# A change to a kernel

A Trainium2 kernel in Tile for eight cores. Each change is traced through the code before it is run; then its result is given, and at the end why.

## The reference

~~~python
import numpy as np
import jax
import jax.numpy as jnp
def _softmax(x, axis=-1):
    return jax.nn.softmax(x, axis=axis)
def _gelu(x):
    return jax.nn.gelu(x, approximate=True)
def _silu(x):
    return jax.nn.silu(x)
def _sigmoid(x):
    return jax.nn.sigmoid(x)
def _layernorm(x, axis=-1, eps=1e-05):
    m = jnp.mean(x, axis=axis, keepdims=True)
    v = jnp.var(x, axis=axis, keepdims=True)
    return (x - m) / jnp.sqrt(v + eps)
def _scatter_add(tgt, idx, src, axis=0):
    return tgt.at[idx].add(src)
def _segment_sum(src, seg, n):
    return jax.ops.segment_sum(src, seg, n)
kernel_name = 'mk_xattn_seq_d1_seqx_r4_0fcf36'
def setup_float32(seed: int=0):
    np.random.seed(seed)
    _w = jnp.asarray
    def _rec_inputs():
        import jax
        import jax.numpy as jnp
        _rk = jax.random.key(0)
        x = -0.0002928 + 1 * jax.random.normal(jax.random.fold_in(_rk, 1), (16, 256, 512), jnp.float32)
        _lenS = 256 - jax.random.randint(jax.random.fold_in(_rk, 7), (16,), 0, max(1, 256 // 4) + 1, jnp.int32)
        _lenS2 = 256 - jax.random.randint(jax.random.fold_in(_rk, 8), (16,), 0, max(1, 256 // 4) + 1, jnp.int32)
        _ctx_2048P = jax.random.normal(jax.random.fold_in(_rk, 11), (16, 16, 512), jnp.float32)
        _ctx_2048c = jax.random.dirichlet(jax.random.fold_in(_rk, 511), 0.3 * jnp.ones((16,), jnp.float32), (16, 256))
        _ctx_2048t = jnp.einsum('bsk,bkd->bsd', _ctx_2048c, _ctx_2048P)
        _ctx_2048t = _ctx_2048t * jax.lax.rsqrt(jnp.mean(jnp.square(_ctx_2048t)) + 1e-12) * 0.953939
        ctx_2048 = -1.39393e-06 + 0.999914 * (_ctx_2048t + 0.3 * jax.random.normal(jax.random.fold_in(_rk, 611), (16, 256, 512), jnp.float32))
        return (x, ctx_2048)
    x, ctx_2048 = _rec_inputs()
    def _L0_xattn_setup():
        import math
        import jax, jax.numpy as jnp
        import numpy as np
        C = 256
        H = 16
        DH = C // H
        EPS = 1e-05
        def pos_enc(c, T, dtype):
            pos = jnp.arange(T, dtype=jnp.float32)[:, None]
            div = jnp.exp(jnp.arange(0, c, 2, dtype=jnp.float32) * (-math.log(10000.0) / c))
            ang = pos * div
            pe = jnp.zeros((T, c), dtype=jnp.float32)
            pe = pe.at[:, 0::2].set(jnp.sin(ang)).at[:, 1::2].set(jnp.cos(ang))
            return pe.T.astype(dtype)
        def layer_norm(x, g, b):
            mu = jnp.mean(x, axis=-1, keepdims=True)
            var = jnp.mean(jnp.square(x - mu), axis=-1, keepdims=True)
            return (x - mu) * jax.lax.rsqrt(var + EPS) * g + b
        key = jax.random.key(0)
        ks = jax.random.split(key, 16)
        s = 1.0 / math.sqrt(C)
        inp = {'zt_prev': jax.random.normal(ks[0], (2, C, 512), jnp.float32), 'za': jax.random.normal(ks[1], (2, C, 512), jnp.float32), 'Wq': jax.random.normal(ks[2], (C, C), jnp.float32) * s, 'Wk': jax.random.normal(ks[3], (C, C), jnp.float32) * s, 'Wv': jax.random.normal(ks[4], (C, C), jnp.float32) * s, 'Wo': jax.random.normal(ks[5], (C, C), jnp.float32) * s, 'ln_q_g': jnp.ones((C,), jnp.float32), 'ln_q_b': jnp.zeros((C,), jnp.float32), 'ln_kv_g': jnp.ones((C,), jnp.float32), 'ln_kv_b': jnp.zeros((C,), jnp.float32), 'ffn_ln_g': jnp.ones((C,), jnp.float32), 'ffn_ln_b': jnp.zeros((C,), jnp.float32), 'W1': jax.random.normal(ks[6], (C, 2 * C), jnp.float32) * s, 'b1': jnp.zeros((2 * C,), jnp.float32), 'W2': jax.random.normal(ks[7], (2 * C, C), jnp.float32) * (1.0 / math.sqrt(2 * C)), 'b2': jnp.zeros((C,), jnp.float32)}
        return inp
    _L0_xattn_all = _L0_xattn_setup()
    _L0_xattn_in = {k: v for k, v in _L0_xattn_all.items() if k in ('Wq', 'Wk', 'Wv', 'Wo', 'ln_q_g', 'ln_q_b', 'ln_kv_g', 'ln_kv_b', 'ffn_ln_g', 'ffn_ln_b', 'W1', 'b1', 'W2', 'b2')}
    del _L0_xattn_all
    return {'x': x, 'ctx_2048': ctx_2048, 'L0_xattn_Wq': _L0_xattn_in['Wq'], 'L0_xattn_Wk': _L0_xattn_in['Wk'], 'L0_xattn_Wv': _L0_xattn_in['Wv'], 'L0_xattn_Wo': _L0_xattn_in['Wo'], 'L0_xattn_ln_q_g': _L0_xattn_in['ln_q_g'], 'L0_xattn_ln_q_b': _L0_xattn_in['ln_q_b'], 'L0_xattn_ln_kv_g': _L0_xattn_in['ln_kv_g'], 'L0_xattn_ln_kv_b': _L0_xattn_in['ln_kv_b'], 'L0_xattn_ffn_ln_g': _L0_xattn_in['ffn_ln_g'], 'L0_xattn_ffn_ln_b': _L0_xattn_in['ffn_ln_b'], 'L0_xattn_W1': _L0_xattn_in['W1'], 'L0_xattn_b1': _L0_xattn_in['b1'], 'L0_xattn_W2': _L0_xattn_in['W2'], 'L0_xattn_b2': _L0_xattn_in['b2']}
def reference_float32(x, ctx_2048, L0_xattn_Wq, L0_xattn_Wk, L0_xattn_Wv, L0_xattn_Wo, L0_xattn_ln_q_g, L0_xattn_ln_q_b, L0_xattn_ln_kv_g, L0_xattn_ln_kv_b, L0_xattn_ffn_ln_g, L0_xattn_ffn_ln_b, L0_xattn_W1, L0_xattn_b1, L0_xattn_W2, L0_xattn_b2):
    import jax
    import jax.numpy as jnp
    def _L0_xattn_ref(zt_prev, za, Wq, Wk, Wv, Wo, ln_q_g, ln_q_b, ln_kv_g, ln_kv_b, ffn_ln_g, ffn_ln_b, W1, b1, W2, b2):
        import math
        import jax, jax.numpy as jnp
        import numpy as np
        C = 256
        H = 16
        DH = C // H
        EPS = 1e-05
        def pos_enc(c, T, dtype):
            pos = jnp.arange(T, dtype=jnp.float32)[:, None]
            div = jnp.exp(jnp.arange(0, c, 2, dtype=jnp.float32) * (-math.log(10000.0) / c))
            ang = pos * div
            pe = jnp.zeros((T, c), dtype=jnp.float32)
            pe = pe.at[:, 0::2].set(jnp.sin(ang)).at[:, 1::2].set(jnp.cos(ang))
            return pe.T.astype(dtype)
        def layer_norm(x, g, b):
            mu = jnp.mean(x, axis=-1, keepdims=True)
            var = jnp.mean(jnp.square(x - mu), axis=-1, keepdims=True)
            return (x - mu) * jax.lax.rsqrt(var + EPS) * g + b
        B, _, Tq = zt_prev.shape
        Tk = za.shape[-1]
        q = jnp.transpose(zt_prev + pos_enc(C, Tq, zt_prev.dtype)[None], (0, 2, 1))
        kv = jnp.transpose(za + pos_enc(C, Tk, za.dtype)[None], (0, 2, 1))
        q = layer_norm(q, ln_q_g, ln_q_b)
        kv = layer_norm(kv, ln_kv_g, ln_kv_b)
        def split(x):
            Bt, T, _ = x.shape
            return jnp.transpose(x.reshape(Bt, T, H, DH), (0, 2, 1, 3))
        Q = split(q @ Wq)
        K = split(kv @ Wk)
        V = split(kv @ Wv)
        attn = jnp.einsum('bhqd,bhkd->bhqk', Q, K) / math.sqrt(DH)
        ctx = jnp.einsum('bhqk,bhkd->bhqd', jax.nn.softmax(attn, axis=-1), V)
        ctx = jnp.transpose(ctx, (0, 2, 1, 3)).reshape(B, Tq, C)
        y = ctx @ Wo
        r = y + q
        h = layer_norm(r, ffn_ln_g, ffn_ln_b)
        h = jax.nn.gelu(h @ W1 + b1, approximate=False) @ W2 + b2
        out = h + r
        return jnp.transpose(out, (0, 2, 1))
    x = _L0_xattn_ref(x, ctx_2048, L0_xattn_Wq, L0_xattn_Wk, L0_xattn_Wv, L0_xattn_Wo, L0_xattn_ln_q_g, L0_xattn_ln_q_b, L0_xattn_ln_kv_g, L0_xattn_ln_kv_b, L0_xattn_ffn_ln_g, L0_xattn_ffn_ln_b, L0_xattn_W1, L0_xattn_b1, L0_xattn_W2, L0_xattn_b2)
    return x
_drawn_inputs = setup_float32
def setup_float32(seed=0):
    import zlib
    import numpy as np
    out = dict(_drawn_inputs(seed))
    spreads = {'L0_xattn_ln_q_g': (1.0, 0.2),
     'L0_xattn_ln_q_b': (0.0, 0.1),
     'L0_xattn_ln_kv_g': (1.0, 0.2),
     'L0_xattn_ln_kv_b': (0.0, 0.1),
     'L0_xattn_ffn_ln_g': (1.0, 0.2),
     'L0_xattn_ffn_ln_b': (0.0, 0.1),
     'L0_xattn_b1': (0.0, 0.1),
     'L0_xattn_b2': (0.0, 0.1)}
    factors = {}
    for name, (base, spread) in spreads.items():
        noise = np.random.default_rng([zlib.crc32(name.encode()), seed]).standard_normal(out[name].shape)
        drawn = base * np.exp(spread * noise) if base else spread * noise
        out[name] = jnp.asarray(drawn.astype(out[name].dtype))
    for name, factor in factors.items():
        out[name] = (out[name] * factor).astype(out[name].dtype)
    return out
def setup_inputs():
    return {k: jnp.asarray(v).astype(jnp.bfloat16) for k, v in setup_float32(0).items()}
def reference(**inputs):
    out = reference_float32(**{k: v.astype(jnp.float32) for k, v in inputs.items()})
    return jax.tree.map(lambda v: v.astype(jnp.bfloat16), out)
~~~

## The kernel

This version passes the check below. Parts that the changes do not touch are left out, as marked.

~~~python
import math
import numpy as np
import ml_dtypes
import concourse.bass as bass
import concourse.tile as tile
from concourse import mybir
from concourse.libnrt import get_dma_mask_from_physical, logical_to_physical_core_id
BF = mybir.dt.bfloat16
F32 = mybir.dt.float32
I32 = mybir.dt.int32
ALU = mybir.AluOpType
ACT = mybir.ActivationFunctionType
AX = mybir.AxisListType
ET = mybir.EngineType
C, T, H, DH, NB = 256, 512, 16, 16, 2
EPS = 1e-5
SAFE_QK2 = 57600.0
SPEC = 8
def input_shard_spec():
    ax = ("core_a", "core_b", "hbm")
    return {"x": (ax, None, None), "ctx_2048": (ax, None, None)}
def _consts():
# ... lines 23 to 34 left out
    small = np.concatenate([ident, mean, ones, blk], axis=1)
    return pe.astype(ml_dtypes.bfloat16), small.astype(ml_dtypes.bfloat16), np.concatenate([blk, ident[:, 64:68], ident[:, 0:4]], axis=1).astype(np.float32)
def kernel(tc: tile.TileContext, ins: dict, outs: list) -> None:
    nc = tc.nc
    W = {k.replace("L0_xattn_", ""): v for k, v in ins.items()}
# ... lines 40 to 44 left out
    with ExitStack() as es:
        pool = lambda name, bufs, **k: es.enter_context(tc.tile_pool(name=name, bufs=bufs, **k))
        cst = pool("cst", 1)
        wk = pool("wk", 2)
        pp = pool("pp", 10)
        psS = pool("psS", 3, space=bass.MemoryType.PSUM)
        psV = pool("psV", 1, space=bass.MemoryType.PSUM)
        psM = pool("psM", 1, space=bass.MemoryType.PSUM)
        pieces = [(0, 0, T), (1, 0, 256), (1, 256, 128), (1, 384, 128)]
        land = [cst.tile([128, 8, 2 * n], BF, name=f"land{i}") for i, (_, _, n) in enumerate(pieces)]
        cc = es.enter_context(
            tc.collective(replica_groups=[list(range(8))], shared_outs=[l[:] for l in land], sems=4)
        )
        es.enter_context(tc.manual_schedule(engines={ET.Activation, ET.DVE, ET.PE, ET.Pool}))
        mm = nc.tensor.matmul
        V, G, A = nc.vector, nc.gpsimd, nc.scalar
        xr = [cst.tile([128, 2, T], BF, name=f"xr{b}") for b in range(NB)]
        cr = [cst.tile([128, 2, T], BF, name=f"cr{b}") for b in range(NB)]
        pe = cst.tile([128, 2, T], BF, name="pe")
        small = cst.tile([128, 392], BF, name="small")
        mask = cst.tile([128, 16], F32, name="mask")
        wqkv = cst.tile([128, 2, 3, C], BF, name="wqkv")
# ... lines 67 to 69 left out
        def ldv(eng, n):
            k = 4 if n == "b1" else 2
            vec[n] = cst.tile([128, k], BF, name="v_" + n)
            eng.dma_start(out=vec[n][:], in_=W[n].rearrange("(k p) -> p k", p=128))
        for k in range(2):
            nc.sync.dma_start(out=xr[0][:, k], in_=view(x_d, 0)[:, k])
            A.dma_start(out=pe[:, k], in_=pe_d[:, k * T : k * T + T])
        nc.sync.dma_start(out=small[:], in_=small_d[:])
        nc.sync.dma_start(out=cr[0][:], in_=view(c_d, 0))
        A.preload_act_table_set("natural_log_exp_and_others")
        ldw(nc.sync, 0, "Wq")
        ldw(nc.sync, 1, "Wk")
        for n in ("ln_q_g", "ln_kv_g", "ln_q_b"):
            ldv(G, n)
        G.dma_start(out=mask[:], in_=mask_d[:])
        ldw(nc.sync, 2, "Wv")
        nc.sync.dma_start(out=cr[1][:], in_=view(c_d, 1))
        nc.sync.dma_start(out=xr[1][:], in_=view(x_d, 1))
        wo = cst.tile([128, 2, C], BF, name="wo")
        w1 = cst.tile([128, 2, 2 * C], BF, name="w1")
        w2 = cst.tile([128, 4, C], BF, name="w2")
        ident, meanm, ones, blk = (small[:, 0:128], small[:, 128:256], small[:, 256:384], small[:, 384:392])
        QM = [cst.tile([128, H, T], BF, name=f"QM{b}") for b in range(NB)]
        KA = [[cst.tile([128, T], BF, name=f"KA{b}{e}") for e in range(2)] for b in range(NB)]
        KB = [[cst.tile([128, T], BF, name=f"KB{b}{e}") for e in range(2)] for b in range(NB)]
        VA = [cst.tile([128, 4, H, 17], BF, name=f"VA{b}") for b in range(NB)]
        neghalf = cst.tile([128, 4], F32, name="neghalf")
        zero = cst.tile([128, T], BF, name="zero")
# ... lines 98 to 102 left out
        for e in range(2):
            V.memset(KB[0][e][0:64, :], 1.0)
        zb = lambda n: zero[:].unsqueeze(1).to_broadcast([128, n, T])
        nc.sync.dma_start(out=QM[0][:, 8:16, :], in_=zb(8))
        def misc(shape, dt=F32, big=False):
            if big:
                return psS.tile(shape, dt, name="S")
            return psM.tile(shape, dt, name="M")
        wc = cst.tile([128, 2, 3, C], BF, name="wc")
        w1c = cst.tile([128, 2, 2 * C], BF, name="w1c")
        bq = cst.tile([128, 2], F32, name="bq")
        b1f = cst.tile([128, 4], F32, name="b1f")
        b2f = cst.tile([128, 2], F32, name="b2f")
        gf = cst.tile([128, 2], F32, name="gf")
        bqf = cst.tile([128, 2], F32, name="bqf")
        bvc = cst.tile([128, 2], BF, name="bvc")
        gkf = cst.tile([128, 2], F32, name="gkf")
        def matvec(ps, w, v, n):
            for m in range(n):
                for k in range(2):
                    mm(ps[:, m : m + 1], w[:, k, m * 128 : m * 128 + 128], v[:, k : k + 1], start=k == 0, stop=k == 1)
        def prep_w1():
            wg = wk.tile([128, 2, 2 * C], BF, name="qraw", bufs=1)
            for k in range(2):
                V.tensor_scalar(wg[:, k, :], w1[:, k], vec["ffn_ln_g"][:, k : k + 1], None, ALU.mult)
            yield
            ps = misc([128, T])
            for k in range(2):
                mm(ps[:], meanm, wg[:, k, :], start=k == 0, stop=k == 1)
            for k in range(2):
                V.tensor_tensor(w1c[:, k], wg[:, k, :], ps[:], ALU.subtract)
            yield
        def prep_bias():
            ps = misc([128, 8])
            matvec(ps[:, 0:2], wqkv[:, :, 2, :], vec["ln_kv_b"], 2)
            matvec(ps[:, 2:6], w1, vec["ffn_ln_b"], 4)
            V.tensor_copy(bvc[:], ps[:, 0:2])
            V.tensor_tensor(b1f[:], ps[:, 2:6], vec["b1"][:], ALU.add)
            V.tensor_copy(b2f[:], vec["b2"][:])
            yield
            ps = misc([128, 2])
            matvec(ps, wo, bvc, 2)
            V.tensor_tensor(bqf[:], ps[:], vec["ln_q_b"][:], ALU.add)
            yield
        def stat_mm(ps, xp, sq, n):
            for i, src in enumerate((xp, sq)):
                for t in range(n // 128):
                    for k in range(2):
                        mm(ps[:, i, t : t + 1], src[:, k, t * 128 : t * 128 + 128], meanm[:, 0:1], start=k == 0, stop=k == 1)
        def rstd_steps(ps, n, res, act=False):
            nt = n // 128
            st = wk.tile([128, 2, 4], F32, name="st", bufs=4)
            rs = wk.tile([128, 4], F32, name="rs", bufs=4)
# ... lines 156 to 158 left out
            nm2 = wk.tile([128, 4], F32, name="nm2")
            V.scalar_tensor_tensor(nm2[:, :nt], st[:, 0, :nt], -1.0, st[:, 0, :nt], ALU.mult, ALU.mult)
            yield
            ve = wk.tile([128, 4], F32, name="ve")
            V.scalar_tensor_tensor(ve[:, :nt], st[:, 1, :nt], EPS, nm2[:, :nt], ALU.add, ALU.add)
            if act:
                ln = wk.tile([128, 4], F32, name="ln")
# ... lines 166 to 170 left out
        def rstd(ps, n):
            res = []
            for _ in rstd_steps(ps, n, res):
                pass
            return res
        def diag(col, n):
            dg = wk.tile([128, T], BF, name="dg")
            for t in range(n // 128):
                V.tensor_scalar(dg[:, t * 128 : t * 128 + 128], ident, col[:, t : t + 1], None, ALU.mult)
            return dg
        def proj(ps, i, e, src):
            for k in range(2):
                mm(ps, wc[:, k, i, e * 128 : e * 128 + 128], src[:, k, :], start=k == 0, stop=k == 1)
        rq = [cst.tile([128, 2, T], BF, name=f"rq{b}") for b in range(NB)]
        bcs = [cst.tile([128, 3, T], BF, name=f"bcs{b}") for b in range(NB)]
        qcs = [cst.tile([128, 2, T], BF, name=f"qc{b}") for b in range(NB)]
        cp = [cst.tile([128, 2, T], BF, name=f"cp{b}") for b in range(NB)]
        xp = [cst.tile([128, 2, T], BF, name=f"xp{b}") for b in range(NB)]
        flag = [cst.tile([1, 1], I32, name=f"flag{b}") for b in range(NB)]
        st_x, rs_x, rs_c = {}, {}, {}
        def k_done(b, e):
            G.tensor_copy(KB[b][e][64:128, :], KA[b][e][64:128, :])
        def q_mask(b, e, qt, j, E=V):
            E.tensor_scalar(QM[b][:, 8 * e + j, :], qt, bq[:, e : e + 1], mask[:, j : j + 1], ALU.add, ALU.mult)
        def q_done(b, e, qt, js):
            V.tensor_scalar(qcs[b][:, e, :], qt, bq[:, e : e + 1], None, ALU.add)
            for j in js:
                nc.sync.dma_start(out=QM[b][16 * j : 16 * j + 16, 8 * e + j, :], in_=qcs[b][16 * j : 16 * j + 16, e, :])
        def job_k(b, e):
            ps = misc([128, T])
            proj(ps[:], 1, e, cp[b])
            V.tensor_tensor(KA[b][e][:], ps[:], bcs[b][:, 0, :], ALU.mult)
            k_done(b, e)
        def job_q(b, e):
            ps = misc([128, T])
            proj(ps[:], 0, e, xp[b])
            qt = wk.tile([128, T], BF, name="qt")
            V.tensor_tensor(qt[:], ps[:], bcs[b][:, 1, :], ALU.mult)
            q_done(b, e, qt[:], range(8))
        def job_v(b, tt):
            ps = misc([128, 2, C]) if b or tt else psV.tile([128, 2, C], F32, name="pv")
            for t in range(2):
                kt = tt * 2 + t
                for k in range(2):
                    mm(ps[:, t, :], cp[b][:, k, kt * 128 : kt * 128 + 128], wc[:, k, 2, :], start=k == 0, stop=k == 1)
            for t in range(2):
                kt = tt * 2 + t
                V.tensor_scalar(
                    VA[b][:, kt, :, 0:16], ps[:, t, :].rearrange("p (h d) -> p h d", h=H), rs_c[b][:, kt : kt + 1], None, ALU.mult
                )
        def job_bc(b, i, col):
            dg = diag(col, T)
            yield
            ps = misc([128, T])
            mm(ps[:], ones, dg[:], start=True, stop=True)
            V.tensor_copy(bcs[b][:, i, :], ps[:])
            yield
        def job_mr(b):
            mr = wk.tile([128, 4], F32, name="mr")
            V.tensor_tensor(mr[:], st_x[b][:, 0, :], rs_x[b][:], ALU.mult)
            yield from job_bc(b, 2, mr)
        def job_res(b):
            for k in range(2):
                G.tensor_tensor(rq[b][:, k, :], xp[b][:, k, :], bcs[b][:, 1, :], ALU.mult)
                G.tensor_tensor(rq[b][:, k, :], rq[b][:, k, :], bcs[b][:, 2, :], ALU.subtract)
            yield
            yield
            yield
            yield
            yield
            for k in range(2):
                V.tensor_scalar(rq[b][:, k, :], rq[b][:, k, :], gf[:, k : k + 1], bqf[:, k : k + 1], ALU.mult, ALU.add)
            yield
        sqq = {}
        def job_sq(b):
            sqq[b] = wk.tile([128, 2, 2, T], BF, name="sqq", bufs=1)
            for e in range(2):
                (V if b + e else G).tensor_tensor(sqq[b][:, 1, e], KA[b][e][:], KA[b][e][:], ALU.mult)
            V.tensor_tensor(sqq[b][:, 0], qcs[b][:], qcs[b][:], ALU.mult)
        def job_check(b):
# ... lines 251 to 255 left out
            mx = wk.tile([128, 2], BF, name="mx")
# ... lines 257 to 261 left out
            m2 = wk.tile([1, 2], F32, name="m2")
            V.tensor_reduce(m2[:], ps[:], AX.X, ALU.max)
            pr = wk.tile([1, 1], F32, name="pr")
# ... lines 265 to 267 left out
        sq = [wk.tile([128, 2, T], BF, name="sq") for _ in range(2)]
        wg = wk.tile([128, 2, 3, C], BF, name="wg0", bufs=1)
        pa = psS.tile([128, 2, T], F32, name="S")
        pb = psS.tile([128, 2, T], F32, name="S")
        pc = psS.tile([128, 2, T], F32, name="S")
        qraw = wk.tile([128, 2, T], BF, name="qraw", bufs=1)
        kraw = wk.tile([128, 2, T], BF, name="kraw", bufs=1)
        def wgain(i, k, g, E):
            E.tensor_scalar(wg[:, k, i, :], wqkv[:, k, i, :], g[:, k : k + 1], None, ALU.mult)
        def wcentre(i, ps, part, ks=(0, 1)):
            for k in ks:
                if part == 0:
                    mm(ps, meanm, wg[:, k, i, :], start=k == 0, stop=k == 1)
                else:
                    V.tensor_tensor(wc[:, k, i, :], wg[:, k, i, :], ps, ALU.subtract)
        pw = psV.tile([128, T], F32, name="pv")
        def warm(n):
            for _ in range(n):
                mm(pw[:], zero[:, 0:128], zero[:], start=True, stop=True)
        def diag2(dg, col, on):
            for t, E in on:
                o = dg[:, t * 128 : t * 128 + 128]
                if E is A:
                    A.activation(o, ident, ACT.Copy, scale=col[:, t : t + 1])
                else:
                    E.tensor_scalar(o, ident, col[:, t : t + 1], None, ALU.mult)
        def warm2(n):
            for _ in range(n):
                mm(pc[:, 1, :], zero[:, 0:128], zero[:], start=True, stop=True)
# ... lines 297 to 304 left out
        stx = psM.tile([128, 2, 4], F32, name="M")
# ... lines 306 to 319 left out
        dgx = wk.tile([128, T], BF, name="dg")
        diag2(dgx, rs_x[0], ((0, G), (1, G), (2, A), (3, A)))
        wcentre(0, pa[:, 0, 0:C], 0)
        stc = psV.tile([128, 2, 4], F32, name="pv")
        stat_mm(stc, cp[0], sq[1], T)
        wcentre(1, pb[:, 0, 0:C], 0)
        psb = psM.tile([128, 2], F32, name="M")
# ... lines 327 to 339 left out
        dgc = wk.tile([128, T], BF, name="dg")
# ... lines 341 to 345 left out
        pk1 = psM.tile([128, T], F32, name="M")
        proj(pk1[:], 1, 1, cp[0])
        pq1 = psV.tile([128, T], F32, name="pv")
        proj(pq1[:], 0, 1, xp[0])
        qt0 = wk.tile([128, T], BF, name="qt")
# ... lines 351 to 363 left out
        def ksel(b, h):
            return (KA if h % 8 < 4 else KB)[b][h // 8]
        def fill(b):
            for e in range(2):
                V.memset(KA[b][e][64:96, :], 1.0)
            for g in range(4):
                row = 64 if g % 2 == 0 else 0
                mt = wk.tile([128, 4, 128], BF, name="mt", bufs=1)
                V.memset(mt[:], 0.0)
                for t in range(4):
                    for j in range(4):
                        ps = psM.tile([128, T], F32, name="M")
                        mm(ps[:], QM[b][:, 4 * g + j, t * 128 : t * 128 + 128], ksel(b, 4 * g)[:], start=True, stop=True)
                        V.tensor_reduce(mt[:, t, row + j : row + j + 1], ps[:], AX.X, ALU.max, negate=True)
                ps = psM.tile([128, T], F32, name="M")
                for t in range(4):
                    mm(ps[:, t * 128 : t * 128 + 128], mt[:, t], ident, start=True, stop=True)
                for j in range(4):
                    col = 8 + 4 * (g % 2) + j
                    V.scalar_tensor_tensor(QM[b][:, 4 * g + j, :], ps[:], mask[:, col : col + 1], QM[b][:, 4 * g + j, :],
                                           ALU.mult, ALU.add)
        def guard(b, engines):
            val = nc.values_load(flag[b][0:1, 0:1], engines=engines, min_val=0, max_val=1,
                                 skip_runtime_bounds_check_because="a comparison writes 0 or 1")
            return tc.If(val != 0)
        ctx = [cst.tile([128, n // 128, C], BF, name=f"ctx{i}") for i, (_, _, n) in enumerate(pieces)]
        class Unit:
            def __init__(self, piece, pair, kk):
                self.b, self.q0, self.nq = pieces[piece]
                self.piece, self.pair, self.kk = piece, pair, kk
                self.kpb = T // self.nq if self.nq in (128, 256) else 1
                self.ctx = ctx[piece]
            def first(self):
                return self.pair % 2 == 0 and self.kk == 0
            def tiles(self):
                for jj in range(2):
                    for m in range(self.kpb):
                        yield jj, 2 * self.pair + jj, self.kk * self.kpb + m, m * self.nq
            def qk(self, S=None):
                self.S = S if S is not None else psS.tile([128, 2, T], F32, name="S")
                for jj, h, kt, o in self.tiles():
                    mm(self.S[:, jj, o : o + self.nq], ksel(self.b, h)[:, kt * 128 : kt * 128 + 128],
                       QM[self.b][:, h, self.q0 : self.q0 + self.nq], start=True, stop=True)
            def ex(self, again=False):
                n = self.nq * self.kpb
                if not again:
                    self.P = pp.tile([128, 2, T], BF, name="P")
                A.activation(self.P[:, :, :n], self.S[:, :, :n], ACT.Exp, scale=0.25)
            def pvm(self, state):
                ntq = self.nq // 128
                g = self.pair // 2
                first = self.first()
                if first:
                    state["pv"] = psV.tile([128, ntq, 4, 17], F32, name="pv")
                pv = state["pv"]
                for jj, h, kt, o in self.tiles():
                    for t in range(ntq):
                        mm(pv[:, t, h % 4, :], self.P[:, jj, o + t * 128 : o + t * 128 + 128], VA[self.b][:, kt, h, :],
                           start=first, stop=kt == 3, skip_group_check=True)
                        first = False
                if self.pair % 2 == 1 and self.kk == 4 // self.kpb - 1:
                    rc = wk.tile([128, 4, 4], F32, name="rc")
                    V.reciprocal(rc[:, :ntq], pv[:, :, :, 16])
                    V.tensor_tensor(
                        self.ctx[:, :, 64 * g : 64 * g + 64].rearrange("p t (j d) -> p t j d", j=4),
                        pv[:, :, :, 0:16],
                        rc[:, :ntq].unsqueeze(3).to_broadcast([128, ntq, 4, 16]),
                        ALU.mult,
                    )
        def units(piece):
            nq = pieces[piece][2]
            kpb = T // nq if nq in (128, 256) else 1
            return [Unit(piece, p, kk) for p in range(8) for kk in range(4 // kpb)]
        ob = [cst.tile([128, 2, n], BF, name=f"ob{i}") for i, (_, _, n) in enumerate(pieces)]
        hs = [cst.tile([128, 4, n], BF, name=f"hs{i}") for i, (_, _, n) in enumerate(pieces)]
        hp = [cst.tile([128, 4, n], F32, name=f"hp{i}") for i, (_, _, n) in enumerate(pieces[:1])]
        rr = [cst.tile([128, 2, n], BF, name=f"rr{i}") for i, (_, _, n) in enumerate(pieces)]
        cT = [cst.tile([128, 2, n], BF, name=f"cT{i}") for i, (_, _, n) in enumerate(pieces)]
        rz = [cst.tile([128, 2, n], BF, name=f"rz{i}") for i, (_, _, n) in enumerate(pieces)]
        rsr = {}
        def p_tr(i, ks=(0, 1), big=False):
            ntq = pieces[i][2] // 128
            tp = misc([128, 2, T], BF, big=big)
            for k in ks:
                for t in range(ntq):
                    nc.tensor.transpose(tp[:, k, t * 128 : t * 128 + 128], ctx[i][:, t, k * 128 : k * 128 + 128], ident)
            n = pieces[i][2]
            V.tensor_copy(cT[i][:, ks[0] : ks[-1] + 1, :], tp[:, ks[0] : ks[-1] + 1, :n])
        def p_wo(i, ms):
            b, q0, n = pieces[i]
            ps = misc([128, len(ms), n])
            for a, m in enumerate(ms):
                for k in range(2):
                    mm(ps[:, a, :], wo[:, k, m * 128 : m * 128 + 128], cT[i][:, k, :], start=k == 0, stop=k == 1)
            sl = slice(ms[0], ms[-1] + 1)
            V.tensor_tensor(rr[i][:, sl, :], ps[:], rq[b][:, sl, q0 : q0 + n], ALU.add)
        def p_sq(i):
            sq = wk.tile([128, 2, T], BF, name="sq")
            V.tensor_tensor(sq[:, :, : pieces[i][2]], rr[i][:], rr[i][:], ALU.mult)
            return sq
        def p_stat(i, sq):
            n = pieces[i][2]
            ps = misc([128, 2, 4])
            stat_mm(ps, rr[i], sq, n)
            rsr[i] = rstd(ps, n)[1]
        def p_bc(i):
            n = pieces[i][2]
            dg = diag(rsr[i], n)
            yield
            ps = misc([128, T])
            mm(ps[:, :n], ones, dg[:, :n], start=True, stop=True)
            bc = wk.tile([128, T], BF, name="bcr")
            V.tensor_copy(bc[:, :n], ps[:, :n])
            for k in range(2):
                V.tensor_tensor(rz[i][:, k, :], rr[i][:, k, :], bc[:, :n], ALU.mult)
            yield
        def hp1():
            hp.append(wk.tile([128, 4, pieces[1][2]], F32, name="sqq", bufs=1))
        def w1_mm(ps, i, m):
            for k in range(2):
                mm(ps, w1c[:, k, m * 128 : m * 128 + 128], rz[i][:, k, :], start=k == 0, stop=k == 1)
        def p_w1(i, ms):
            n = pieces[i][2]
            ps = misc([128, len(ms), n])
            for a, m in enumerate(ms):
                w1_mm(ps[:, a, :], i, m)
            for a, m in enumerate(ms):
                V.tensor_scalar(hp[i][:, m, :], ps[:, a, :], b1f[:, m : m + 1], None, ALU.add)
        def gelu(i):
            A.activation(hs[i][:], hp[i][:], ACT.Gelu)
        def p_w2(i, ms, big=False):
            n = pieces[i][2]
            ps = misc([128, len(ms), n], big=big)
            for a, m in enumerate(ms):
                for k in range(4):
                    mm(ps[:, a, :], w2[:, k, m * 128 : m * 128 + 128], hs[i][:, k, :], start=k == 0, stop=k == 3)
            for a, m in enumerate(ms):
                V.scalar_tensor_tensor(ob[i][:, m, :], ps[:, a, :], b2f[:, m : m + 1], rr[i][:, m, :], ALU.add, ALU.add)
        def send(i):
            b, q0, n = pieces[i]
            dst = lambda k: out_d[:, k * 128 : k * 128 + 128, q0 : q0 + n].rearrange("(r b) p t -> b p r t", b=2)[b]
            for arm in tc.SwitchCoreId([ET.Pool, ET.SP], n=128):
                rank = arm.logical % 8
                to = logical_to_physical_core_id(arm.logical - rank, arm.node_id_4)
                me = int(arm) % 128
                if rank:
                    cc.remote_dma(
                        land[i][:, rank, :], ob[i][:].rearrange("p k t -> p (k t)"), remote_sem=cc.sems[i],
                        pid=to % 8, routing_id=arm.pa.rid, dma_engine_mask=get_dma_mask_from_physical(me, to),
                    )
                else:
                    cc.wait_entry_barrier(synchronizes=[land[i][:]])
                    tot = 0
                    for r in range(1, 8):
                        src = logical_to_physical_core_id(arm.logical + r, arm.node_id_4)
                        tot += bin(get_dma_mask_from_physical(src, to)).count("1")
                    cc.wait_inc(cc.sems[i], tot, acquire=[land[i][:]])
                    for k in range(2):
                        nc.sync.dma_start(out=dst(k)[:, 0], in_=ob[i][:, k, :])
                        nc.sync.dma_start(out=dst(k)[:, 1:8], in_=land[i][:, 1:8, k * n : k * n + n])
        U = units(0) + units(1) + units(2) + units(3)
        n0, n1, n2 = 32, 48, 56
        at = {}
        def put(u, f):
            at.setdefault(u, []).append(f)
        def spread(us, make):
            box = []
            def go():
                if not box:
                    box.append(make())
                next(box[0])
            for u in us:
                put(u, go)
        def v0():
            psv = psV.tile([128, C], F32, name="pv")
            wcentre(2, psv[:], 0)
            wcentre(2, psv[:], 1)
        sqs = {}
        chk0 = job_check(0)
        def sq1(src, key):
            sqs[key] = wk.tile([128, 2, T], BF, name="sq")
            G.tensor_tensor(sqs[key][:], src[:], src[:], ALU.mult)
        def stat1(src, key):
            ps = misc([128, 2, 4])
            stat_mm(ps, src, sqs[key], T)
            return rstd(ps, T)
        def stat1c():
            rs_c[1] = stat1(cp[1], "c")[1]
        def stat1x():
            st_x[1], rs_x[1] = stat1(xp[1], "x")
        def x1():
            V.tensor_tensor(xp[1][:], xr[1][:], pe[:], ALU.add)
            sqs["x"] = wk.tile([128, 2, T], BF, name="sq")
            V.tensor_tensor(sqs["x"][:], xp[1][:], xp[1][:], ALU.mult)
        def k01():
            qt = wk.tile([128, T], BF, name="qt")
            V.tensor_tensor(qt[:], qraw[:, 1, :], pc[:, 0, :], ALU.mult)
            q_done(0, 0, qt0[:], range(4, 8))
            q_done(0, 1, qt[:], range(8))
            nc.sync.dma_start(out=QM[1][:], in_=zb(16))
            nc.sync.dma_start(out=wo[:], in_=W["Wo"].rearrange("(k p) c -> p k c", p=128))
            nc.sync.dma_start(out=w1[:], in_=W["W1"].rearrange("(k p) c -> p k c", p=128))
            nc.sync.dma_start(out=w2[:], in_=W["W2"].rearrange("(k p) c -> p k c", p=128))
            job_sq(0)
            for e in range(2):
                k_done(0, e)
            G.tensor_tensor(cp[1][:], cr[1][:], pe[:], ALU.add)
            sq1(cp[1], "c")
            for n in ("ln_kv_b", "ffn_ln_g", "ffn_ln_b", "b1", "b2"):
                ldv(G, n)
        def ones1():
            for e in range(2):
                G.memset(KB[1][e][0:64, :], 1.0)
# ... lines 577 to 585 left out
        put(10, stat1x)
        spread((11, 12), lambda: job_bc(1, 0, rs_c[1]))
        spread((13, 14), lambda: job_bc(1, 1, rs_x[1]))
        put(16, lambda: job_k(1, 0))
        put(18, lambda: job_q(1, 0))
        put(20, lambda: job_k(1, 1))
        put(22, lambda: job_q(1, 1))
        put(23, lambda: job_sq(1))
        spread((26, 27), lambda: job_check(1))
        put(28, lambda: job_v(1, 0))
        put(30, lambda: job_v(1, 1))
        put(23, lambda: V.tensor_copy(gf[:], vec["ln_q_g"][:]))
        spread((32, 33), lambda: job_mr(0))
        spread((34, 35), lambda: job_mr(1))
        spread((36, 37), prep_bias)
        spread((34, 35, 36, 37, 38, 39), lambda: job_res(0))
        spread((37, 39), prep_w1)
        spread((38, 39, 40, 41, 42, 45), lambda: job_res(1))
        put(40, lambda: p_tr(0))
        put(42, lambda: p_wo(0, (0,)))
        put(43, lambda: p_wo(0, (1,)))
        put(43, lambda: sqs.__setitem__("r0", p_sq(0)))
        put(45, lambda: p_stat(0, sqs["r0"]))
        spread((47, 48), lambda: p_bc(0))
        put(49, lambda: p_tr(1))
        put(50, lambda: p_wo(1, (0, 1)))
        put(50, lambda: sqs.__setitem__("r1", p_sq(1)))
        put(51, lambda: p_w1(0, (0,)))
        put(52, lambda: p_stat(1, sqs["r1"]))
        put(53, lambda: p_w1(0, (1,)))
        spread((54, 55), lambda: p_bc(1))
        put(55, lambda: p_w1(0, (2,)))
        put(56, lambda: p_w1(0, (3,)))
        put(57, hp1)
        put(57, lambda: p_w1(1, (0, 1)))
        put(58, lambda: p_w1(1, (2, 3)))
        put(59, lambda: gelu(0))
        put(59, lambda: gelu(1))
        put(59, lambda: A.preload_act_table_set("natural_log_exp_and_others"))
        put(59, lambda: p_tr(2))
        put(60, lambda: p_wo(2, (0, 1)))
        put(60, lambda: sqs.__setitem__("r2", p_sq(2)))
        put(60, lambda: p_w2(0, (0,)))
        put(60, lambda: p_w2(0, (1,)))
        put(60, lambda: send(0))
        put(60, lambda: p_stat(2, sqs["r2"]))
        put(61, lambda: p_w2(1, (0, 1)))
        put(61, lambda: send(1))
        spread((61, 62), lambda: p_bc(2))
        U[0].qk()
        U[1].qk()
        state = {}
        done = 0
        for i, u in enumerate(U):
            u.ex()
            if i + 2 < len(U):
                U[i + 2].qk()
            lag = SPEC if i < SPEC else max(1, 2 * SPEC - i - 1)
# ... lines 644 to 648 left out
            if i == SPEC - 1:
                with guard(0, [ET.PE, ET.DVE, ET.Activation]):
                    fill(0)
                    for w in U[:SPEC]:
                        w.qk(U[SPEC].S)
                        w.ex(again=True)
                    for w in U[SPEC : SPEC + 2]:
                        w.qk(w.S)
            if i + 3 == n0:
                with guard(1, [ET.PE, ET.DVE]):
                    fill(1)
        A.preload_act_table_set("gelu_and_others")
        b, q0, n = pieces[3]
        p_tr(3, (0,))
        while done < len(U):
            U[done].pvm(state)
            done += 1
        def ffn1(i):
            ph = psS.tile([128, 2, T], F32, name="S")
            for m in range(4):
                w1_mm(ph[:, 0, m * 128 : m * 128 + 128], i, m)
            return ph
        def act(i, src):
            for m in range(4):
                A.activation(hs[i][:, m, :], src[:, m * 128 : m * 128 + 128], ACT.Gelu, bias=b1f[:, m : m + 1])
        def ffn2(i):
            po = psS.tile([128, 2, T], F32, name="S")
            for m in range(2):
                for k in range(4):
                    mm(po[:, m, :n], w2[:, k, m * 128 : m * 128 + 128], hs[i][:, k, :], start=k == 0, stop=k == 3)
            return po
        def ffn3(i, po):
            for m in range(2):
                V.scalar_tensor_tensor(ob[i][:, m, :], po[:, m, :n], b2f[:, m : m + 1], rr[i][:, m, :], ALU.add, ALU.add)
        act(2, ffn1(2)[:, 0])
        p_tr(3, (1,))
        ps = misc([128, 2, n])
        for m in range(2):
            for k in range(2):
                mm(ps[:, m, :], wo[:, k, m * 128 : m * 128 + 128], cT[3][:, k, :], start=k == 0, stop=k == 1)
        V.tensor_tensor(rr[3][:], ps[:], rq[b][:, :, q0 : q0 + n], ALU.add)
        sq3 = p_sq(3)
        ps = misc([128, 2, 4])
        stat_mm(ps, rr[3], sq3, n)
        _, rs = rstd(ps, n)
        po = ffn2(2)
        ph = psS.tile([128, 2, T], F32, name="S")
        for m in range(4):
            for k in range(2):
                mm(ph[:, 0, m * 128 : m * 128 + 128], w1c[:, k, m * 128 : m * 128 + 128], rr[3][:, k, :], start=k == 0, stop=k == 1)
        ffn3(2, po)
        send(2)
        dg = diag(rs, n)
        pbc = misc([128, T])
        mm(pbc[:, :n], ones, dg[:, :n], start=True, stop=True)
        bc = wk.tile([128, T], BF, name="bcr")
        V.tensor_copy(bc[:, :n], pbc[:, :n])
        hn = wk.tile([128, 4, 128], F32, name="kraw", bufs=1)
        V.tensor_tensor(hn[:], ph[:, 0, :].rearrange("p (m t) -> p m t", m=4),
                        bc[:, :n].unsqueeze(1).to_broadcast([128, 4, n]), ALU.mult)
        act(3, hn[:].rearrange("p m t -> p (m t)"))
        ffn3(3, ffn2(3))
        send(3)
~~~

## The check

Each version is built for the chip and then run in the instruction-level simulator with its race detector on. The run must end, and the outputs must be finite and agree with the reference within bounds. A version can fail by a data race, a semaphore race, a deadlock, NaN or inf, wrong values, a read of memory that it has not written, or a refusal by the build. The simulator fills memory that was never written with NaN and refuses most reads of bytes that still belong to an earlier tile. Tile gives a tile its slot at its first write; tiles of one tag take their slots in the order in which the code first writes them, while other ready work may be reordered; a deadlock over slots is found when the kernel is built. The race detector takes semaphore waits and drains, with what follows from them, as order. Queue order serves between TensorE's matmuls and transposes, except in the row-tile case below; on another engine it does not order a compute instruction's write after an earlier compute instruction's read, whatever the distance. It also counts as data races, when nothing orders them, two engines on one PSUM bank and 32-partition quadrant, reads included; two matmuls from different row tiles of one tiling mode into one bank and quadrant; and two Pool instructions in which different Q7 cores both read or both write the same 16 partitions, the cores being counted from each operand's start partition. A wait on an engine's compute instruction covers its earlier compute instructions. Most reads of SBUF or PSUM bytes last written under another tensor's name are refused, padding included.

## Change 1, to the kernel above

~~~diff
--- before.py
+++ after.py
@@ -50,10 +50,10 @@
         psS = pool("psS", 3, space=bass.MemoryType.PSUM)
         psV = pool("psV", 1, space=bass.MemoryType.PSUM)
         psM = pool("psM", 1, space=bass.MemoryType.PSUM)
-        pieces = [(0, 0, T), (1, 0, 256), (1, 256, 128), (1, 384, 128)]
-        land = [cst.tile([128, 8, 2 * n], BF, name=f"land{i}") for i, (_, _, n) in enumerate(pieces)]
+        pieces = [(0, 0, T), (1, 0, 256), (1, 256, 256)]
+        land = [cst.tile([128, 2, 8, n], BF, name=f"land{i}") for i, (_, _, n) in enumerate(pieces)]
         cc = es.enter_context(
-            tc.collective(replica_groups=[list(range(8))], shared_outs=[l[:] for l in land], sems=4)
+            tc.collective(replica_groups=[list(range(8))], shared_outs=[l[:] for l in land], sems=5)
         )
         es.enter_context(tc.manual_schedule(engines={ET.Activation, ET.DVE, ET.PE, ET.Pool}))
         mm = nc.tensor.matmul
@@ -499,7 +499,7 @@
                     mm(ps[:, a, :], w2[:, k, m * 128 : m * 128 + 128], hs[i][:, k, :], start=k == 0, stop=k == 3)
             for a, m in enumerate(ms):
                 V.scalar_tensor_tensor(ob[i][:, m, :], ps[:, a, :], b2f[:, m : m + 1], rr[i][:, m, :], ALU.add, ALU.add)
-        def send(i):
+        def send(i, ks=(0, 1), sem=0):
             b, q0, n = pieces[i]
             dst = lambda k: out_d[:, k * 128 : k * 128 + 128, q0 : q0 + n].rearrange("(r b) p t -> b p r t", b=2)[b]
             for arm in tc.SwitchCoreId([ET.Pool, ET.SP], n=128):
@@ -507,22 +507,25 @@
                 to = logical_to_physical_core_id(arm.logical - rank, arm.node_id_4)
                 me = int(arm) % 128
                 if rank:
-                    cc.remote_dma(
-                        land[i][:, rank, :], ob[i][:].rearrange("p k t -> p (k t)"), remote_sem=cc.sems[i],
-                        pid=to % 8, routing_id=arm.pa.rid, dma_engine_mask=get_dma_mask_from_physical(me, to),
-                    )
+                    for k in ks:
+                        cc.remote_dma(
+                            land[i][:, k, rank, :], ob[i][:, k, :], remote_sem=cc.sems[sem + k * (len(ks) == 1)],
+                            pid=to % 8, routing_id=arm.pa.rid, dma_engine_mask=get_dma_mask_from_physical(me, to),
+                        )
                 else:
-                    cc.wait_entry_barrier(synchronizes=[land[i][:]])
+                    here = [land[i][:, k] for k in ks]
+                    cc.wait_entry_barrier(synchronizes=here)
                     tot = 0
                     for r in range(1, 8):
                         src = logical_to_physical_core_id(arm.logical + r, arm.node_id_4)
                         tot += bin(get_dma_mask_from_physical(src, to)).count("1")
-                    cc.wait_inc(cc.sems[i], tot, acquire=[land[i][:]])
-                    for k in range(2):
+                    for k in ks:
                         nc.sync.dma_start(out=dst(k)[:, 0], in_=ob[i][:, k, :])
-                        nc.sync.dma_start(out=dst(k)[:, 1:8], in_=land[i][:, 1:8, k * n : k * n + n])
-        U = units(0) + units(1) + units(2) + units(3)
-        n0, n1, n2 = 32, 48, 56
+                    cc.wait_inc(cc.sems[sem + ks[0] * (len(ks) == 1)], tot * len(ks), acquire=here)
+                    for k in ks:
+                        nc.sync.dma_start(out=dst(k)[:, 1:8], in_=land[i][:, k, 1:8, :])
+        U = units(0) + units(1) + units(2)
+        n0 = len(units(0))
         at = {}
         def put(u, f):
             at.setdefault(u, []).append(f)
@@ -595,43 +598,33 @@
         put(28, lambda: job_v(1, 0))
         put(30, lambda: job_v(1, 1))
         put(23, lambda: V.tensor_copy(gf[:], vec["ln_q_g"][:]))
-        spread((32, 33), lambda: job_mr(0))
-        spread((34, 35), lambda: job_mr(1))
-        spread((36, 37), prep_bias)
-        spread((34, 35, 36, 37, 38, 39), lambda: job_res(0))
-        spread((37, 39), prep_w1)
-        spread((38, 39, 40, 41, 42, 45), lambda: job_res(1))
-        put(40, lambda: p_tr(0))
-        put(42, lambda: p_wo(0, (0,)))
-        put(43, lambda: p_wo(0, (1,)))
-        put(43, lambda: sqs.__setitem__("r0", p_sq(0)))
-        put(45, lambda: p_stat(0, sqs["r0"]))
-        spread((47, 48), lambda: p_bc(0))
-        put(49, lambda: p_tr(1))
-        put(50, lambda: p_wo(1, (0, 1)))
-        put(50, lambda: sqs.__setitem__("r1", p_sq(1)))
-        put(51, lambda: p_w1(0, (0,)))
-        put(52, lambda: p_stat(1, sqs["r1"]))
-        put(53, lambda: p_w1(0, (1,)))
-        spread((54, 55), lambda: p_bc(1))
-        put(55, lambda: p_w1(0, (2,)))
-        put(56, lambda: p_w1(0, (3,)))
-        put(57, hp1)
-        put(57, lambda: p_w1(1, (0, 1)))
-        put(58, lambda: p_w1(1, (2, 3)))
-        put(59, lambda: gelu(0))
-        put(59, lambda: gelu(1))
-        put(59, lambda: A.preload_act_table_set("natural_log_exp_and_others"))
-        put(59, lambda: p_tr(2))
-        put(60, lambda: p_wo(2, (0, 1)))
-        put(60, lambda: sqs.__setitem__("r2", p_sq(2)))
-        put(60, lambda: p_w2(0, (0,)))
-        put(60, lambda: p_w2(0, (1,)))
-        put(60, lambda: send(0))
-        put(60, lambda: p_stat(2, sqs["r2"]))
-        put(61, lambda: p_w2(1, (0, 1)))
-        put(61, lambda: send(1))
-        spread((61, 62), lambda: p_bc(2))
+        spread((24, 25), lambda: job_mr(0))
+        spread((26, 27, 28, 29, 33, 34), lambda: job_res(0))
+        spread((31, 32), prep_bias)
+        spread((31, 33), prep_w1)
+        spread((33, 34), lambda: job_mr(1))
+        spread((35, 36, 37, 38, 39, 41), lambda: job_res(1))
+        put(35, lambda: p_tr(0))
+        put(36, lambda: p_wo(0, (0,)))
+        put(37, lambda: p_wo(0, (1,)))
+        put(37, lambda: sqs.__setitem__("r0", p_sq(0)))
+        put(39, lambda: p_stat(0, sqs["r0"]))
+        spread((41, 42), lambda: p_bc(0))
+        for m in range(4):
+            put(43 + m, lambda m=m: p_w1(0, (m,)))
+        put(48, lambda: gelu(0))
+        put(48, lambda: A.preload_act_table_set("natural_log_exp_and_others"))
+        put(49, lambda: p_w2(0, (0,)))
+        put(51, lambda: p_w2(0, (1,)))
+        put(51, lambda: send(0))
+        put(53, lambda: p_tr(1))
+        put(54, lambda: p_wo(1, (0, 1)))
+        put(54, lambda: sqs.__setitem__("r1", p_sq(1)))
+        put(56, lambda: p_stat(1, sqs["r1"]))
+        spread((58, 59), lambda: p_bc(1))
+        put(60, hp1)
+        put(60, lambda: p_w1(1, (0, 1)))
+        put(61, lambda: p_w1(1, (2, 3)))
         U[0].qk()
         U[1].qk()
         state = {}
@@ -658,54 +651,47 @@
                 with guard(1, [ET.PE, ET.DVE]):
                     fill(1)
         A.preload_act_table_set("gelu_and_others")
-        b, q0, n = pieces[3]
-        p_tr(3, (0,))
+        gelu(1)
+        b, q0, n = pieces[2]
+        p_tr(2, (0,))
         while done < len(U):
             U[done].pvm(state)
             done += 1
-        def ffn1(i):
-            ph = psS.tile([128, 2, T], F32, name="S")
-            for m in range(4):
-                w1_mm(ph[:, 0, m * 128 : m * 128 + 128], i, m)
-            return ph
-        def act(i, src):
-            for m in range(4):
-                A.activation(hs[i][:, m, :], src[:, m * 128 : m * 128 + 128], ACT.Gelu, bias=b1f[:, m : m + 1])
-        def ffn2(i):
-            po = psS.tile([128, 2, T], F32, name="S")
-            for m in range(2):
-                for k in range(4):
-                    mm(po[:, m, :n], w2[:, k, m * 128 : m * 128 + 128], hs[i][:, k, :], start=k == 0, stop=k == 3)
-            return po
-        def ffn3(i, po):
-            for m in range(2):
-                V.scalar_tensor_tensor(ob[i][:, m, :], po[:, m, :n], b2f[:, m : m + 1], rr[i][:, m, :], ALU.add, ALU.add)
-        act(2, ffn1(2)[:, 0])
-        p_tr(3, (1,))
+        p_tr(2, (1,))
         ps = misc([128, 2, n])
         for m in range(2):
             for k in range(2):
-                mm(ps[:, m, :], wo[:, k, m * 128 : m * 128 + 128], cT[3][:, k, :], start=k == 0, stop=k == 1)
-        V.tensor_tensor(rr[3][:], ps[:], rq[b][:, :, q0 : q0 + n], ALU.add)
-        sq3 = p_sq(3)
+                mm(ps[:, m, :], wo[:, k, m * 128 : m * 128 + 128], cT[2][:, k, :], start=k == 0, stop=k == 1)
+        V.tensor_tensor(rr[2][:], ps[:], rq[b][:, :, q0 : q0 + n], ALU.add)
+        sq2 = p_sq(2)
+        def ffn2(i, m):
+            po = psS.tile([128, 2, T], F32, name="S")
+            for k in range(4):
+                mm(po[:, 0, :n], w2[:, k, m * 128 : m * 128 + 128], hs[i][:, k, :], start=k == 0, stop=k == 3)
+            return po
+        def ffn3(i, m, po):
+            V.scalar_tensor_tensor(ob[i][:, m, :], po[:, 0, :n], b2f[:, m : m + 1], rr[i][:, m, :], ALU.add, ALU.add)
+        po = [ffn2(1, m) for m in range(2)]
         ps = misc([128, 2, 4])
-        stat_mm(ps, rr[3], sq3, n)
+        stat_mm(ps, rr[2], sq2, n)
         _, rs = rstd(ps, n)
-        po = ffn2(2)
         ph = psS.tile([128, 2, T], F32, name="S")
         for m in range(4):
             for k in range(2):
-                mm(ph[:, 0, m * 128 : m * 128 + 128], w1c[:, k, m * 128 : m * 128 + 128], rr[3][:, k, :], start=k == 0, stop=k == 1)
-        ffn3(2, po)
-        send(2)
+                mm(ph[:, m // 2, (m % 2) * n : (m % 2) * n + n], w1c[:, k, m * 128 : m * 128 + 128], rr[2][:, k, :],
+                   start=k == 0, stop=k == 1)
+        for m in range(2):
+            ffn3(1, m, po[m])
         dg = diag(rs, n)
         pbc = misc([128, T])
         mm(pbc[:, :n], ones, dg[:, :n], start=True, stop=True)
         bc = wk.tile([128, T], BF, name="bcr")
         V.tensor_copy(bc[:, :n], pbc[:, :n])
-        hn = wk.tile([128, 4, 128], F32, name="kraw", bufs=1)
-        V.tensor_tensor(hn[:], ph[:, 0, :].rearrange("p (m t) -> p m t", m=4),
-                        bc[:, :n].unsqueeze(1).to_broadcast([128, 4, n]), ALU.mult)
-        act(3, hn[:].rearrange("p m t -> p (m t)"))
-        ffn3(3, ffn2(3))
-        send(3)
+        send(1, sem=1)
+        hn = wk.tile([128, 4, n], F32, name="sqq2", bufs=1)
+        for m in range(4):
+            V.tensor_tensor(hn[:, m], ph[:, m // 2, (m % 2) * n : (m % 2) * n + n], bc[:, :n], ALU.mult)
+            A.activation(hs[2][:, m, :], hn[:, m], ACT.Gelu, bias=b1f[:, m : m + 1])
+        for m in range(2):
+            ffn3(2, m, ffn2(2, m))
+            send(2, (m,), sem=2)
~~~

### Trace

1. The diff in order.
 - `pieces` goes from four to three: (0,0,512), (1,0,256), (1,256,256). `land[i]` becomes `[128, 2, 8, n]`. `sems` goes from 4 to 5.
 - `send(i, ks, sem)`: one remote DMA per k, the semaphore index is computed, and the core-0 store of `ob` moves before the wait.
 - `U` becomes three lists, `n0 = len(units(0))`, and `n1`, `n2` go.
 - The `put`/`spread` table moves: mr, res, bias and w1 earlier, piece 0 finished by unit 51, piece 1 at 53 to 61.
 - Tail: `gelu(1)` after the loop; one-bank `ffn2(i, m)` on tag S; `ph` over two banks; `hn` under the new tag `sqq2`, 4 KiB; `send(1)`, then `send(2)` twice.

2. Unit count. Piece 0 has nq=512, kpb=1: 8*4 = 32. Pieces 1 and 2 have nq=256, kpb=2: 8*2 = 16 each. The total is 64 and `n0` is 32, so `i + 3 == n0` still fires at 29. In `tiles`, kpb=2 gives offsets 0 and 256, 512 columns per jj, one bank each. The printed lines use `n1` and `n2` nowhere; lines 644-648 are not shown.

3. Semaphores. `send(0)`: both k use `cc.sems[0]`, as `len(ks) == 1` is false. The wait is `tot * len(ks)`, that is 2*tot, where `tot` sums the mask bits over ranks 1 to 7. At up to 16 bits per mask that is at most 224. Could the wait pass with one half missing? It needs every increment of both DMAs of all seven senders, so a partial set cannot meet it. `send(1, sem=1)` uses index 1. `send(2, (0,), sem=2)` increments and awaits 2+0; `send(2, (1,), sem=2)` increments and awaits 2+1 = 3. Four indices are used of five, with no sharing between sends. The Trainium skill warns about two in-flight DMAs on one semaphore where a wait covers only the first; here the wait covers both.

4. Transfer shapes. Source `ob[i][:, k, :]` is [128, n], and so is `land[i][:, k, rank, :]`. The store reads `land[i][:, k, 1:8, :]`, [128, 7, n], as `dst(k)[:, 1:8]` asks. Rank 0's land slot is never read; its data comes from `ob`. The read of `land` stands after `wait_inc(..., acquire=here)` with the same k, and the early store reads only local `ob`, tracked from DVE's write. For piece 2, the send of k=0 reads `ob[2][:, 0]` while `ffn3(2, 1, ...)` writes `ob[2][:, 1]`: disjoint bytes.

5. Early residual work. `job_mr(0)` runs at 24 and 25, writing `bcs[0][:, 2]`; `job_res(0)` reads it on Pool at 26. The sixth `next` falls on 34 and reads `gf` (copied at 23) and `bqf` (second step of `prep_bias`, at 32). Batch 1: `bcs[1][:, 2]` at 34, Pool at 35, DVE at 41. `p_wo(0)` at 36 and `p_wo(1)` at 54 thus read finished `rq`. `st` and `rs` have 4 slots, taken by the two statistics of each batch. The fifth user is `p_stat(0)` at 39, after both `job_mr` reads at 24 and 33; `rs_c[1]` was last read at 30 by `job_v(1, 1)`.

6. Single-slot tags. psM has one bank. At 31 `prep_bias` opens and reads its tile, while `prep_w1` touches no PSUM; 32 is the second bias tile; 33 is the w1 tile, then `job_mr(1)` only builds its diag; 34 its broadcast. No visible generator holds a psM tile across another's first write. `job_check(1)` at 26 and 27 is partly unseen, but its companion `job_res(0)` uses no PSUM, and the guard at 29 comes after both. `qraw` is rewritten at 31, after `k01` has read `qraw[:, 1, :]`; the placement of `k01` is unseen, though `prep_w1` needs its `w1` load as well. `hp1` takes `sqq` at 60, whose previous tile belongs to `job_check(1)` at 27.

7. Attention to projection. Unit 31's `pvm` comes at 32 with lag 1, so `p_tr(0)` at 35 reads complete `ctx[0]`. Unit 47 comes at 48, `p_tr(1)` at 53. In the tail, `p_tr(2, (0,))` needs heads 0 to 7, units 48 to 55, all done; `p_tr(2, (1,))` stands after the `while done < len(U)` loop. With n=256 each transposed k fills columns 0 to 255, exactly what is copied.

8. Piece 0's FFN: `rz[0]` is ready at 42, `p_w1` writes `hp[0]` at 43 to 46, with `m=m` binding each value, gelu at 48 and `p_w2` at 49 and 51 before `send(0)`. Piece 1: statistics at 56, `rz[1]` at 59, `hp[1]` full at 61, `gelu(1)` after the loop. Gelu is followed by a preload of the exp set before the next `ex`.

9. Do the tail's S slots close a cycle? There are three slots of two banks. po0, po1 and ph follow units 61, 62 and 63, whose readers are `ex` calls before `gelu(1)` on ScalarE. PE needs `hs[1]`, which `gelu(1)` on ScalarE writes from `hp[1]`, filled by DVE at 60 and 61. `ffn2(2, 0)` waits for po0, freed by `ffn3(1, 0)`, which is earlier on DVE than the `hn` products; `ffn2(2, 1)` waits for po1 likewise. No cycle appears.

10. `ph` arithmetic: m=0..3 lands at bank m//2, columns 0 or 256. Each k pair closes before the next start flag in that bank, so a cleared bit loses no sum. Multiplying by `bc` afterwards commutes with W1, whose centring is in `w1c`; the bias enters in the Gelu. Each `hn` product has one PSUM input and one SBUF input. ScalarE reads SBUF `hn`, so it shares no bank with DVE.

11. SBUF, since `sqq2` adds 4096 bytes. Per partition, small tiles padded to 32:
 - land 32768; xr, cr, pe 10240; small, mask 864; wqkv, wo, w1, w2 8192; QM 32768; KA, KB 8192; VA 4352; neghalf, zero 1056; wc, w1c 5120; small vectors, flags 544; rq, bcs, qcs, cp, xp 22528; ctx, ob, rr, cT, rz 20480; hs, hp 16384: 163488.
 - wk: qraw 2048, kraw 2048, sq 4096, wg0 3072, dg, qt, bcr 6144, mt 1024, sqq 4096, sqq2 4096, visible small ones 832: 27456.
 - pp 10*2048 = 20480.
 The sum is 211424. The Trainium skill gives 224 KiB less 16 KiB, about 208 KiB, so about 1,400 bytes remain for tiles in unseen lines. The printed tiles fit; the margin is narrow.

12. Weighing: no printed line gives a fault in order, values or coverage. The riskiest new access is core 0's read of `land[2][:, k, 1:8, :]` per half, closed by `wait_inc` on index 2 or 3 with `acquire=here`. The remaining doubt is SBUF space and how the builder takes partial `synchronizes` regions. The forecast is a pass, with a refusal over space as the likeliest failure.

Verdict before the run: it passes the check (chance of passing: 75 in 100).

### Result

The version passed the check.

## Why change 1 passed

A near version gave wrong values:

~~~text
AssertionError: relative error 1.102276e-01 > 2e-2
assert 0.11022758304965773 < 0.02
~~~

From that version to this one:

~~~diff
--- before.py
+++ after.py
@@ -660,7 +660,7 @@
         p_tr(2, (1,))
         ps = misc([128, 2, n])
-        for k in range(2):
-            for m in range(2):
-                mm(ps[:, m, :], wo[:, k, m * 128 : m * 128 + 128], cT[2][:, k, :], start=k == 0, stop=k == 1, skip_group_check=True)
+        for m in range(2):
+            for k in range(2):
+                mm(ps[:, m, :], wo[:, k, m * 128 : m * 128 + 128], cT[2][:, k, :], start=k == 0, stop=k == 1)
         V.tensor_tensor(rr[2][:], ps[:], rq[b][:, :, q0 : q0 + n], ALU.add)
         sq2 = p_sq(2)
~~~

The easiest place to break is the tail's output projection. `ps = misc([128, 2, n])` with n = 256 is 2*256*4 = 2048 bytes, so both `m` halves share one PSUM bank. The deciding rule comes from the Trainium skill's PSUM page: a matmul with the start flag clears the written bits of the whole bank over the quadrants it writes, and a matmul without it overwrites where the bit is clear.

The passing order, `for m in range(2):` outside `for k in range(2):`, finishes each k pair before the next `start=k == 0`. The bits that the second group's start clears belong to a sum that is already complete.

The near version puts `k` outside. For k=0, m=0 fills columns 0 to 255, then m=1 starts and clears their bits. For k=1, m=0 overwrites, losing its `cT[2][:, 0, :]` product, while m=1 adds correctly. `rr[2][:, 0, :]` is then wrong, and it feeds the statistics, the FFN and the final residual of piece 2. Nothing there is NaN, which fits the reported relative error of 1.102276e-01. The message names no instruction, but these loops are the only lines that differ. The near version also carries `skip_group_check=True`, so likely a group check was silenced.

On a chip. No chip run of this version is shown, and a pass in the simulator leaves that open.

The trace in hindsight. The forecast was right. Step 10 applied the deciding rule, but only to `ph` ("Each k pair closes before the next start flag in that bank"); the projection into `ps` through `wo`, where the near version broke, was never tested for it. Step 6 has a slip: the `sqq` tile before `hp1` "belongs to `job_check(1)` at 27"; it is made and written by `job_sq(1)` at 23. Step 11's sum recounts to 211424, leaving about 1,400 bytes. The pass settles its doubt about space, and step 12's about partial `synchronizes` regions, for this build and simulator. Steps 5, 6 and 7 rested partly on left-out lines: parts of `rstd_steps` and `job_check`, the placement of `k01` and the `pvm` loop.

To carry over. When a change reorders or reshapes matmul loops, check for every accumulation tile that shares one PSUM bank whether a second start flag falls before the first group's last matmul, above all where `skip_group_check=True` is added.
